# A change to a kernel

A Trainium2 kernel in Tile for eight cores. Each change is traced through the code before it is run; then its result is given, and at the end why.

## The inputs

From the reference program:

~~~python
kernel_name = 'mk_seq_preln_d1_jaxref_r8_5135a7'
~~~

The reference program's inputs, by name, type and shape, before any split over the cores:

~~~text
L0_attn_x: bfloat16 [32, 256, 128]
L0_attn_Wq: bfloat16 [128, 1024]
L0_attn_bq: bfloat16 [1024]
L0_attn_Wk: bfloat16 [128, 1024]
L0_attn_bk: bfloat16 [1024]
L0_attn_Wv: bfloat16 [128, 1024]
L0_attn_bv: bfloat16 [1024]
L0_attn_Wo: bfloat16 [1024, 128]
L0_attn_bo: bfloat16 [128]
L0_ffn_w_gate: bfloat16 [352, 128]
L0_ffn_w_up: bfloat16 [352, 128]
L0_ffn_w_down: bfloat16 [128, 352]
~~~

## The kernel

This version passes the check below.

~~~python
import contextlib
from concourse import bass, mybir
from concourse.kernels.custom_comms.operand import get_peer_info
from concourse.libnrt import PhysicalAddress
from concourse.replica_groups import logical_to_physical_core_id
F32 = mybir.dt.float32
BF = mybir.dt.bfloat16
FP16 = mybir.dt.float16
U16 = mybir.dt.uint16
ALU = mybir.AluOpType
ACTF = mybir.ActivationFunctionType
AX = mybir.AxisListType
OFF = 1.0 / 16.0
EPS = 1e-5
NB = 4
WS = 16.0
D = 128
HD = 1024
I = 352
NBLK_I = I // 16
NSEND = 8
JS = I // 8
FW = 2 * JS + 48
WR = 112
LEAD = 9000.0
GROUPS = [(0, 0, 2), (1, 0, 2), (2, 0, 2), (3, 0, 1), (3, 1, 1)]
LAT = {"PE": 0, "DVE": 127, "ACT": 120, "POOL": 110, "SP": 0, "DMA": 0, "NET": 0, "NOP": 0}
XLAT = 195
WINDOW = 200
LOAD = {"PE": 0, "DVE": 1.0, "ACT": 0.2, "POOL": 0, "SP": 0, "DMA": 0, "NET": 0, "NOP": 0}
class Plan:
    def __init__(self):
        self.ops, self.writers, self.lead, self.vlead = [], {}, 0.0, None
    def op(self, alts, r=(), w=(), alloc=None, free=(), at=0, mode=0):
        k = len(self.ops)
        lead = self.lead if self.vlead is None or alts[0][0] == "PE" else self.vlead
        deps = sorted({d for key in r for d in self.writers[key]})
        for key in w:
            self.writers.setdefault(key, []).append(k)
        self.ops.append(dict(alts=alts, deps=deps, alloc=alloc, free=free, at=at, lead=lead, w=w, mode=mode))
        return k
    def priorities(self):
        ops = self.ops
        n = len(ops)
        tail = [0.0] * n
        for k in reversed(range(n)):
            o = ops[k]
            a = o["alts"][0]
            tail[k] += a[1]
            for d in o["deps"]:
                e = ops[d]["alts"][0][0]
                tail[d] = max(tail[d], tail[k] + (LAT[e] if e == a[0] else XLAT))
        return [tail[k] + ops[k]["lead"] for k in range(n)]
    def schedule(self, nbanks, prio):
        ops = self.ops
        n = len(ops)
        lat = lambda a, b: LAT[a] if a == b else XLAT
        succ = [[] for _ in range(n)]
        for k, o in enumerate(ops):
            for d in o["deps"]:
                succ[d].append(k)
        left = [len(o["deps"]) for o in ops]
        pool = {k for k in range(n) if left[k] == 0}
        clock, banks, owner, order = {}, [0.0] * nbanks, {}, []
        self.busy = {}
        while pool:
            cand = []
            for k in pool:
                o = ops[k]
                t0 = o["at"]
                if o["alloc"]:
                    free = [x for x in banks if x is not None]
                    if not free:
                        continue
                    t0 = max(t0, min(free))
                pick = None
                for eng, dur, fn, *cond in o["alts"]:
                    if cond and (ops[cond[0][0]]["alt"] != 0) != cond[0][1]:
                        continue
                    t = max(t0, clock.get(eng, 0))
                    for d in o["deps"]:
                        t = max(t, ops[d]["end"] + lat(ops[d]["eng"], eng))
                    if eng == "PE":
                        dur = dur * (0.43 if t < 17000 else 0.53 if t < 38000 else 0.65)
                    cost = t + dur * (1 + LOAD[eng])
                    if pick is None or cost < pick[5]:
                        pick = (t, k, eng, t + dur, fn, cost)
                cand.append(pick)
            first = min(cand)
            best = min((c for c in cand if c[2] == first[2] and c[0] <= first[0] + WINDOW), key=lambda c: -prio[c[1]])
            t, k, eng, end, fn, _ = best
            o = ops[k]
            pool.discard(k)
            if o["alloc"]:
                i = min((x, i) for i, x in enumerate(banks) if x is not None)[1]
                banks[i] = None
                owner[o["alloc"]] = i
                o["bank"] = i
            o["end"], o["eng"], o["fn"], o["t0"] = end, eng, fn, t
            o["alt"] = [a[2] for a in o["alts"]].index(fn)
            self.busy[eng] = self.busy.get(eng, 0) + end - t
            if eng != "NOP":
                clock[eng] = end
            for key in o["free"]:
                banks[owner[key]] = end + XLAT
            order.append((t, len(order), k))
            for j in succ[k]:
                left[j] -= 1
                if left[j] == 0:
                    pool.add(j)
        assert len(order) == n
        return max(clock.values()), [(k, ops[k]["fn"], ops[k].get("bank")) for _, _, k in sorted(order)]
KCH = [(0, 128), (128, 128), (256, 96)]
def input_shard_spec():
    return {
        "L0_attn_x": (("core_a", "core_b", "hbm"), None, None),
        "L0_ffn_w_down": (("core_a", "core_b", "hbm"), None),
    }
def kernel(tc, ins, outs):
    nc = tc.nc
    with contextlib.ExitStack() as stack:
        cp = stack.enter_context(tc.tile_pool(name="const", bufs=1))
        banks = [
            stack.enter_context(tc.tile_pool(name="ps%d" % i, bufs=1, space=bass.MemoryType.PSUM)) for i in range(8)
        ]
        every = [cp.tile([128, 7, 2 * D], BF, name="every%d" % b) for b in range(NB)]
        wall = cp.tile([128, 8, FW], FP16, name="wall")
        cc = stack.enter_context(
            tc.collective(
                replica_groups=[list(range(8))], shared_outs=[e[:] for e in every] + [wall[:]], sems=NB + 1
            )
        )
        stack.enter_context(tc.manual_schedule())
        body(tc, ins, outs, cp, banks, every, wall, cc)
def body(tc, ins, outs, cp, banks, every, wall, cc):
    nc = tc.nc
    out = outs[0]
    x_in = ins["L0_attn_x"]
    P = Plan()
    op = P.op
    T = {}
    def sb(key, shape, dt=F32):
        T[key] = cp.tile(shape, dt, name=key)
        return T[key]
    def shared(key, shape, dt=F32):
        return T[key] if key in T else sb(key, shape, dt)
    sil = cp.tile([128, 1], F32, name="sil")
    nc.vector.memset(sil[:], 0.0)
    nc.scalar.activation(sil[:], sil[:], ACTF.Silu)
    wz = cp.tile([128, 512], BF, name="wz")
    nc.vector.memset(wz[:], 0.0)
    brow = cp.tile([128, 3, HD], BF, name="brow")
    for j in range(2):
        nc.vector.memset(brow[:, j, :], 0.0)
    for hf in range(2):
        nc.scalar.copy(brow[:, 2, hf * 512 : hf * 512 + 512], wz[:])
    orow = cp.tile([128, 128], BF, name="orow")
    nc.vector.memset(orow[:], 0.0)
    nc.vector.memset(orow[0:1, :], 1.0 / (128 * OFF))
    ident = cp.tile([128, 128], F32, name="ident")
    nc.gpsimd.memset(ident[:], 0.0)
    nc.gpsimd.affine_select(
        out=ident[:], in_=ident[:], compare_op=ALU.not_equal, fill=1.0, base=0,
        pattern=[[-1, 128]], channel_multiplier=1,
    )
    cmat = cp.tile([128, 128], BF, name="cmat")
    nc.vector.tensor_scalar(out=cmat[:], in0=ident[:], scalar1=-1.0 / 128, scalar2=None, op0=ALU.add)
    identb = cp.tile([128, 128], BF, name="identb")
    nc.vector.tensor_copy(identb[:], ident[:])
    identh = cp.tile([128, 128], FP16, name="identh")
    nc.vector.tensor_copy(identh[:], ident[:])
    mhalf = cp.tile([128, 16], F32, name="mhalf")
    nc.gpsimd.memset(mhalf[:], -0.5)
    x_sb = cp.tile([128, NB, 2, D], BF, name="x_sb")
    wk = cp.tile([D, HD], BF, name="wk")
    wv = cp.tile([D, HD], BF, name="wv")
    wq = cp.tile([D, HD], BF, name="wq")
    wo = cp.tile([128, 8, D], BF, name="wo")
    bo1 = cp.tile([128, D], BF, name="bo1")
    nc.gpsimd.memset(bo1[:], 0.0)
    nmb = cp.tile([128, NB * 2], F32, name="nmb")
    wl = cp.tile([128, I], BF, name="wl")
    wsend = cp.tile([128, FW], FP16, name="wsend")
    nc.gpsimd.memset(wl[:], 0.0)
    nc.gpsimd.memset(wsend[:], 0.0)
    xr = x_in.rearrange("b (p t) d -> p b t d", p=128)
    nc.sync.dma_start(out=x_sb[:], in_=xr)
    nc.scalar.dma_start(out=wk[:], in_=ins["L0_attn_Wk"][:, :])
    nc.sync.dma_start(out=brow[0:1, 0, :], in_=ins["L0_attn_bk"][None, :])
    nc.scalar.dma_start(out=wv[:], in_=ins["L0_attn_Wv"][:, :])
    nc.sync.dma_start(out=brow[0:1, 1, :], in_=ins["L0_attn_bv"][None, :])
    nc.sync.dma_start(out=wq[:], in_=ins["L0_attn_Wq"][:, :])
    nc.sync.dma_start(out=wo[:], in_=ins["L0_attn_Wo"].rearrange("(c p) o -> p c o", p=128))
    nc.sync.dma_start(out=brow[0:1, 2, :], in_=ins["L0_attn_bq"][None, :])
    nc.sync.dma_start(out=bo1[0:1, :], in_=ins["L0_attn_bo"][None, :])
    nc.sync.dma_start(out=wl[96:WR, :], in_=ins["L0_ffn_w_down"][:, :])
    pid = nc.sync.partition_id()
    for j, n in enumerate(("w_gate", "w_up")):
        w = ins["L0_ffn_" + n].rearrange("(b r k) d -> r k b d", r=8, k=2)
        for k in range(2):
            p0 = (2 * j + k) * NBLK_I
            nc.sync.dma_start(
                out=wl[p0 : p0 + NBLK_I, 0:D], in_=w[bass.ds(pid, 1), k, :, :].rearrange("r b d -> (r b) d")
            )
    def pe(cycles, fn, r, w, alloc=None, shape=None, dt=F32, free=(), mode=0):
        def run(i):
            if alloc:
                T[alloc] = banks[i].tile(shape, dt, name="bank")
            fn()
        op([("PE", cycles, run)], r, w, alloc=alloc, free=free, mode=mode)
    def claim(key, shape, r, w):
        def run(i):
            T[key] = banks[i].tile(shape, F32, name="bank")
        op([("PE", 0, run)], r, w, alloc=key)
    def act(dur, fn, r, w, free=()):
        op([("ACT", dur, lambda i: fn())], r, w, free=free)
    def dve(dur, fn, r, w, free=()):
        op([("DVE", dur, lambda i: fn())], r, w, free=free)
    def pool(dur, fn, r, w, free=()):
        op([("POOL", dur, lambda i: fn())], r, w, free=free)
    def evac(n, out, key, r, w, free=(), scale=None, engines="AD"):
        def on_act(i):
            o, p = out()
            if scale is None:
                nc.scalar.copy(o, p)
            else:
                nc.scalar.mul(o, p, scale)
        def on_dve(i):
            o, p = out()
            if scale is None:
                nc.vector.tensor_copy(o, p)
            else:
                nc.vector.tensor_scalar(out=o, in0=p, scalar1=scale, scalar2=None, op0=ALU.mult)
        alts = []
        if "A" in engines:
            alts.append(("ACT", 50 + 0.835 * n, on_act))
        if "D" in engines:
            alts.append(("DVE", 69 + 1.045 * n, on_dve))
        op(alts, r, w, free=free)
    def skip(i):
        return None
    def split_lo(n, view, hi, lo, t32, r, hkey, lkey, bank, scale=None):
        def on_act(i):
            if scale is None:
                nc.scalar.copy(t32, view())
            else:
                nc.scalar.mul(t32, view(), scale)
        def direct(i):
            if scale is None:
                nc.vector.tensor_tensor(out=lo, in0=view(), in1=hi, op=ALU.subtract)
            else:
                nc.vector.scalar_tensor_tensor(
                    out=lo, in0=view(), scalar=scale, in1=hi, op0=ALU.mult, op1=ALU.subtract
                )
        k = op([("NOP", 0, skip), ("ACT", 50 + 0.835 * n, on_act)], r, (lkey + "32",))
        op(
            [("DVE", 69 + 1.045 * n, direct, (k, False)), ("NOP", 0, skip, (k, True))],
            tuple(r) + (hkey, lkey + "32"), (lkey + "d",), free=(bank,),
        )
        op(
            [
                ("NOP", 0, skip, (k, False)),
                (
                    "POOL", 45 + 2.1 * n,
                    lambda i: nc.gpsimd.tensor_tensor(out=lo, in0=t32, in1=hi, op=ALU.subtract), (k, True),
                ),
            ], (hkey, lkey + "d"), (lkey,),
        )
    def tt(n, out, in0, in1, alu, r, w, ddur=None, engines="PD"):
        pdur, ddur = 55 + 2.2 * n, ddur or 69 + 1.045 * n
        on = lambda e: (lambda i: e.tensor_tensor(out=out, in0=in0, in1=in1, op=alu))
        alts = []
        if "D" in engines:
            alts.append(("DVE", ddur, on(nc.vector)))
        if "P" in engines:
            alts.append(("POOL", pdur, on(nc.gpsimd)))
        op(alts, r, w)
    for key, at in (
        ("x", 2500), ("wk", 3400), ("bk", 3400), ("wv", 4200), ("bv", 4200), ("wq", 5000), ("wo", 6400),
        ("bq", 6450), ("bo", 6500), ("wf", 11000), ("cm", 2200),
    ):
        op([("NOP", 0, lambda i: None)], w=(key,), at=at)
    def warm():
        w = T["warm"]
        for _ in range(8):
            nc.tensor.matmul(w[:], wz[:, 0:128], wz[:], start=True, stop=True)
    pe(4096, warm, (), ("warm",), alloc="warm", shape=[128, 512], free=("warm",))
    mv1 = cp.tile([128, NB * 2, 2], F32, name="mv1")
    wkh = cp.tile([D, HD], FP16, name="wkh")
    wkl = cp.tile([D, HD], FP16, name="wkl")
    wvc = cp.tile([D, HD], F32, name="wvc")
    wqT = cp.tile([128, 8, D], F32, name="wqT")
    wqh = cp.tile([128, 8, D], FP16, name="wqh")
    wql = cp.tile([128, 8, D], FP16, name="wql")
    def prep_wk(hf):
        sl = slice(hf * 512, hf * 512 + 512)
        k = "pwk%d" % hf
        def mm():
            nc.tensor.matmul(T[k][:], cmat[:], wk[:, sl], start=True, stop=False)
            nc.tensor.matmul(T[k][:], orow[:], brow[:, 0, sl], start=False, stop=True)
        pe(1024, mm, ("wk", "bk", "cm"), (k,), alloc=k, shape=[128, 512])
        evac(512, lambda: (wkh[:, sl], T[k][:]), k, (k,), ("wkh%d" % hf,), scale=WS)
        dve(
            602,
            lambda: nc.vector.scalar_tensor_tensor(
                out=wkl[:, sl], in0=T[k][:], scalar=WS, in1=wkh[:, sl], op0=ALU.mult, op1=ALU.subtract
            ),
            (k, "wkh%d" % hf), ("wkl%d" % hf,), free=(k,),
        )
    def prep_wv(hf):
        sl = slice(hf * 512, hf * 512 + 512)
        k = "pwv%d" % hf
        def mm():
            nc.tensor.matmul(T[k][:], cmat[:], wv[:, sl], start=True, stop=False)
            nc.tensor.matmul(T[k][:], orow[:], brow[:, 1, sl], start=False, stop=True)
        pe(1024, mm, ("wv", "bv", "cm"), (k,), alloc=k, shape=[128, 512])
        evac(512, lambda: (wvc[:, sl], T[k][:]), k, (k,), ("wvc%d" % hf,), free=(k,))
    def prep_wq():
        def half(hf):
            hs = slice(hf * 4, hf * 4 + 4)
            k = "pwq%d" % hf
            def mm():
                for c in range(4):
                    for a in range(2):
                        h = 4 * (hf * 2 + c // 2) + 2 * a + c % 2
                        o, hc = T[k][a * 64 : a * 64 + 64, c, :], slice(h * 64, h * 64 + 64)
                        nc.tensor.matmul(o, wq[:, hc], cmat[:], start=True, stop=False)
                        nc.tensor.matmul(o, brow[:, 2, hc], orow[:], start=False, stop=True)
            pe(1024, mm, ("wq", "bq", "cm"), (k,), alloc=k, shape=[128, 4, D], mode=1)
            evac(512, lambda: (wqh[:, hs, :], T[k][:]), None, (k,), ("wqh%d" % hf,))
            split_lo(
                512, lambda: T[k][:], wqh[:, hs, :], wql[:, hs, :], wqT[:, hs, :], (k,), "wqh%d" % hf, "wql%d" % hf, k
            )
        half(0)
        half(1)
    def quant_w():
        nb = NBLK_I
        mx = sb("wmx", [WR, nb])
        sc = sb("wsc", [WR, nb])
        rs = sb("wrs", [WR, nb])
        v = sb("wqv", [WR, I])
        v2 = sb("wqv2", [WR, I])
        c = sb("wqc", [WR, I])
        q = sb("wqq", [WR, I], FP16)
        blk = lambda a: a.rearrange("p (b j) -> p b j", j=16)
        src = blk(wl[0:WR, :])
        bc = lambda a, p0, p1, n: a[p0:p1, 0:n, None].broadcast_to([p1 - p0, n, 16])
        nc.gpsimd.memset(q[:], 0.0)
        dve(
            69 + 1.05 * I,
            lambda: nc.vector.tensor_reduce(out=mx[:], in_=src, axis=AX.X, op=ALU.max, apply_absolute_value=True),
            ("wf",), ("wmx",),
        )
        dve(
            94,
            lambda: nc.vector.tensor_scalar(
                out=sc[:], in0=mx[:], scalar1=1.0 / 6, scalar2=1e-12, op0=ALU.mult, op1=ALU.max
            ), ("wmx",), ("wsc",),
        )
        dve(69 + 6.25 * nb, lambda: nc.vector.reciprocal(rs[:], sc[:]), ("wsc",), ("wr0",))
        dve(
            206,
            lambda: nc.vector.tensor_scalar(
                out=rs[:], in0=rs[:], scalar1=1.0 - 2.0**-14, scalar2=None, op0=ALU.mult
            ), ("wr0",), ("wrs",),
        )
        tt(I, blk(v[:]), src, bc(rs, 0, WR, nb), ALU.mult, ("wrs", "wf"), ("wqv",))
        act(93 + 0.83 * I, lambda: nc.scalar.activation(c[:], v[:], ACTF.Abs, scale=2.0**22), ("wqv",), ("wqc",))
        dve(
            69 + 1.05 * I,
            lambda: nc.vector.scalar_tensor_tensor(
                out=v2[:], in0=c[:], scalar=1.5 * 2.0**22, in1=v[:], op0=ALU.max, op1=ALU.add
            ), ("wqc",), ("wqt",),
        )
        dve(
            69 + 1.05 * I,
            lambda: nc.vector.scalar_tensor_tensor(
                out=v[:], in0=c[:], scalar=1.5 * 2.0**22, in1=v2[:], op0=ALU.max, op1=ALU.subtract, reverse1=True
            ), ("wqt",), ("wqu",),
        )
        tt(D, blk(q[0:96, 0:D]), blk(v[0:96, 0:D]), bc(sc, 0, 96, 8), ALU.mult, ("wqu",), ("wq0",))
        tt(
            I, q[96:WR, :].rearrange("p (j b) -> p b j", j=16), blk(v[96:WR, :]), bc(sc, 96, WR, nb), ALU.mult,
            ("wqu",), ("wq1",), engines="D",
        )
        def mm():
            for ch, (c0, sz) in enumerate(KCH):
                nc.tensor.transpose(T["pwT"][0:sz, ch, :], q[:, c0 : c0 + sz], identh[0:WR, 0:WR])
        pe(340, mm, ("wq0", "wq1", "cm"), ("pwT",), alloc="pwT", shape=[128, 3, WR], dt=FP16)
        G2 = 2 * JS
        evac(G2, lambda: (wsend[:, 0:G2], T["pwT"][:, 0, 0:G2]), None, ("pwT",), ("ws0",))
        evac(
            32,
            lambda: (
                wsend[:, G2 : G2 + 32].rearrange("p (c o) -> p c o", c=2), T["pwT"][:, 0:2, 96:WR]
            ), None, ("pwT",), ("ws1",),
        )
        evac(16, lambda: (wsend[0:96, G2 + 32 : FW], T["pwT"][0:96, 2, 96:WR]), None, ("pwT",), ("ws2",))
        op([("NOP", 0, lambda i: None)], ("ws0", "ws1", "ws2"), ("wsF",), free=("pwT",))
        def go():
            n = cc.remote_dma_broadcast_einops(wall[:], wsend[:], remote_sem=cc.sems[NB], repeat="R p f -> S p R f")
            cc.wait_inc(cc.sems[NB], n, acquire=[wall[:]])
        pool(200, go, ("ws0", "ws1", "ws2"), ("wgo",))
        op([("NET", 3500, lambda i: None)], ("wgo",), ("wall",))
    wg8 = lambda j: wall[:, :, j * JS : j * JS + JS]
    wd8 = lambda c, sz: wall[0:sz, :, 2 * JS + 16 * c : 2 * JS + 16 * c + 16]
    st1 = cp.tile([128, NB * 2, 6], F32, name="st1")
    rstd1 = cp.tile([128, NB * 2], F32, name="rstd1")
    nb1 = cp.tile([128, NB * 2], F32, name="nb1")
    xs = x_sb[:].rearrange("p b t d -> p (b t) d")
    def ln1(b0, b1):
        sl = slice(b0 * 2, b1 * 2)
        n = (b1 - b0) * 2
        def stats(b):
            for i in (b * 2, b * 2 + 1):
                nc.vector.bn_stats(out=st1[:, i, :], in_=xs[:, i, :])
            for i in (b * 2, b * 2 + 1):
                nc.vector.bn_aggr(out=mv1[:, i, :], in_=st1[:, i, :])
        def moments(b):
            i0 = b * 2
            sm = sb("sm%d" % b, [128, 2])
            nbs = sb("nbs%d" % b, [128, 2])
            jk = shared("jk", [128, 2, D])
            def sums(_):
                for t in range(2):
                    nc.scalar.activation(
                        jk[:, t, :], xs[:, i0 + t, :], ACTF.Identity, accum_out=sm[:, t : t + 1]
                    )
            def means(_):
                nc.gpsimd.tensor_scalar(
                    out=nbs[:], in0=sm[:], scalar1=-(128.0**-1.5), scalar2=None, op0=ALU.mult
                )
                nc.gpsimd.tensor_scalar(
                    out=mv1[:, i0 : i0 + 2, 0], in0=sm[:], scalar1=1.0 / 128, scalar2=None, op0=ALU.mult
                )
            def squares(_):
                for t in range(2):
                    nc.scalar.activation(
                        jk[:, t, :], xs[:, i0 + t, :], ACTF.Square, bias=nbs[:, t : t + 1], scale=128.0**-0.5,
                        accum_out=mv1[:, i0 + t, 1:2],
                    )
            k = op([("DVE", 606, lambda _: stats(b)), ("ACT", 586, sums)], ("x", "rstd10"), ("sm%d" % b,))
            op([("NOP", 0, skip, (k, False)), ("POOL", 354, means, (k, True))], ("sm%d" % b,), ("nbs%d" % b,))
            op(
                [("NOP", 0, skip, (k, False)), ("ACT", 772, squares, (k, True))], ("nbs%d" % b,), ("mv1%d" % b0,)
            )
        for b in range(b0, b1):
            if b == 0:
                dve(606, lambda: stats(0), ("x",), ("mv10",))
            else:
                moments(b)
        def rs():
            nc.gpsimd.tensor_scalar(out=rstd1[:, sl], in0=mv1[:, sl, 1], scalar1=EPS, scalar2=None, op0=ALU.add)
            nc.gpsimd.tensor_tensor(out=rstd1[:, sl], in0=rstd1[:, sl], in1=mhalf[:, sl], op=ALU.pow)
        pool(630 + 160 * n, rs, ("mv1%d" % b0,), ("rstd1%d" % b0,))
        def nb():
            nc.gpsimd.tensor_tensor(out=nb1[:, sl], in0=nmb[:, sl], in1=rstd1[:, sl], op=ALU.mult)
            nc.gpsimd.tensor_scalar(out=nb1[:, sl], in0=nb1[:, sl], scalar1=OFF, scalar2=None, op0=ALU.add)
        op(
            [
                (
                    e, c,
                    lambda i, n=n: n.tensor_scalar(
                        out=nmb[:, sl], in0=mv1[:, sl, 0], scalar1=-1.0, scalar2=None, op0=ALU.mult
                    ),
                )
                for e, c, n in (("POOL", 182, nc.gpsimd),)
            ], ("mv1%d" % b0, "rstd1%d" % b0), ["nmb%d" % b for b in range(b0, b1)],
        )
        if b0:
            pool(440, nb, ["nmb%d" % b for b in range(b0, b1)], ["nb%d" % b for b in range(b0, b1)])
    def pre(b):
        B = str(b)
        xt = sb("xt" + B, [128, 2, D])
        xh = sb("xh" + B, [128, 2, D], FP16)
        xl = sb("xl" + B, [128, 2, D], FP16)
        xT = sb("xT" + B, [128, 4, D], FP16)
        gh = sb("gh" + B, [128, D], FP16)
        gl = sb("gl" + B, [128, D], FP16)
        if b == 0:
            for t in range(2):
                dve(
                    256,
                    lambda t=t: nc.vector.tensor_scalar(
                        out=xt[:, t, :], in0=x_sb[:, b, t, :], scalar1=mv1[:, t, 0:1], scalar2=rstd1[:, t : t + 1],
                        op0=ALU.subtract, op1=ALU.mult,
                    ), ("rstd10",), ("xt0",),
                )
            dve(
                202,
                lambda: nc.vector.tensor_scalar(out=xh[:], in0=xt[:], scalar1=OFF, scalar2=None, op0=ALU.add),
                ("xt0",), ("xh0",),
            )
            dve(
                337,
                lambda: nc.vector.scalar_tensor_tensor(
                    out=xl[:], in0=xt[:], scalar=OFF, in1=xh[:], op0=ALU.add, op1=ALU.subtract
                ), ("xh0",), ("xl0",),
            )
        else:
            for t in range(2):
                i = b * 2 + t
                def on_act(_, t=t, i=i):
                    nc.scalar.activation(
                        xt[:, t, :], x_sb[:, b, t, :], ACTF.Identity, bias=nb1[:, i : i + 1], scale=rstd1[:, i : i + 1]
                    )
                def on_dve(_, t=t, i=i):
                    nc.vector.tensor_scalar(
                        out=xt[:, t, :], in0=x_sb[:, b, t, :], scalar1=rstd1[:, i : i + 1], scalar2=nb1[:, i : i + 1],
                        op0=ALU.mult, op1=ALU.add,
                    )
                op([("ACT", 387, on_act), ("DVE", 256, on_dve)], ("nb" + B,), ("xt" + B,))
            op(
                [
                    ("DVE", 202, lambda _: nc.vector.tensor_copy(xh[:], xt[:])),
                    ("POOL", 336, lambda _: nc.gpsimd.tensor_copy(xh[:], xt[:])),
                    ("ACT", 306, lambda _: nc.scalar.copy(xh[:], xt[:])),
                ], ("xt" + B,), ("xh" + B,),
            )
            tt(256, xl[:], xt[:], xh[:], ALU.subtract, ("xt" + B, "xh" + B), ("xl" + B,))
        def gram():
            n = 0
            for a, c in ((xh, xh), (xh, xl), (xl, xh)):
                for t in range(2):
                    nc.tensor.matmul(T["pG" + B][:], a[:, t, :], c[:, t, :], start=(n == 0), stop=(n == 5))
                    n += 1
        pe(768, gram, ("xh" + B, "xl" + B), ("pG" + B,), alloc="pG" + B, shape=[128, D])
        evac(128, lambda: (gh[:], T["pG" + B][:]), None, ("pG" + B,), ("gh" + B,))
        dve(
            202, lambda: nc.vector.tensor_tensor(out=gl[:], in0=T["pG" + B][:], in1=gh[:], op=ALU.subtract),
            ("pG" + B, "gh" + B), ("gl" + B,), free=("pG" + B,),
        )
        def tr():
            for t in range(2):
                nc.tensor.transpose(T["pX" + B][:, t, :], xh[:, t, :], identh[:])
                nc.tensor.transpose(T["pX" + B][:, 2 + t, :], xl[:, t, :], identh[:])
        pe(512, tr, ("xh" + B, "xl" + B, "cm"), ("pX" + B,), alloc="pX" + B, shape=[128, 4, D], dt=FP16)
        evac(512, lambda: (xT[:], T["pX" + B][:]), None, ("pX" + B,), ("xT" + B,), free=("pX" + B,))
    def attn(b):
        B = str(b)
        gh, gl = T["gh" + B], T["gl" + B]
        u = [sb("u%d_" % hf + B, [128, 512]) for hf in range(2)]
        zh = [sb("zh%d_" % hf + B, [128, 4, D], FP16) for hf in range(2)]
        zl = [sb("zl%d_" % hf + B, [128, 4, D], FP16) for hf in range(2)]
        z = [sb("z%d_" % hf + B, [128, 4, D]) for hf in range(2)]
        kv32 = sb("kv32" + B, [128, 8, 64])
        kvh = sb("kvh" + B, [128, 8, 64], FP16)
        kvl = sb("kvl" + B, [128, 8, 64], FP16)
        mh = sb("mh" + B, [128, D + 1], FP16)
        m32 = sb("m32" + B, [128, D])
        msum = sb("msum" + B, [128, 1])
        nrm = sb("nrm" + B, [128, 1])
        ml = sb("ml" + B, [128, D], FP16)
        def stU(hf):
            k = "pU%d_" % hf + B
            sl = slice(hf * 512, hf * 512 + 512)
            def mm():
                nc.tensor.matmul(T[k][:], gh[:], wkh[:, sl], start=True, stop=False)
                nc.tensor.matmul(T[k][:], gh[:], wkl[:, sl], start=False, stop=False)
                nc.tensor.matmul(T[k][:], gl[:], wkh[:, sl], start=False, stop=True)
            pe(1536, mm, ("gh" + B, "gl" + B, "wkh%d" % hf, "wkl%d" % hf), (k,), alloc=k, shape=[128, 512])
            evac(512, lambda: (u[hf][:], T[k][:]), None, (k,), ("u%d_" % hf + B,), free=(k,), scale=1.0 / WS)
        kK = "pK" + B
        def stK(hf):
            def mm():
                for i in range(8):
                    h = hf * 8 + i
                    r = (h // 2 % 2) * 64
                    nc.tensor.matmul(
                        T[kK][r : r + 64, h // 4 * 2 + h % 2, :], u[hf][:, i * 64 : i * 64 + 64], wvc[:, h * 64 : h * 64 + 64],
                        start=True, stop=True,
                    )
            r = ("u%d_" % hf + B, "wvc%d" % hf)
            if hf == 0:
                pe(1024, mm, r, (kK + "0",), alloc=kK, shape=[128, 8, 64], mode=1)
            else:
                pe(1024, mm, r + (kK + "0",), (kK,), mode=1)
        def stZ():
            k0, k1 = "pZ0" + B, "pZ1" + B
            claim(k0, [128, 4, D], ("kvh" + B,), (k0 + "a",))
            def mm():
                zp = (T[k0], T[k1])
                for i in range(4):
                    for n, (kv, wt) in enumerate(((kvh, wqh), (kvh, wql), (kvl, wqh))):
                        for a in range(2):
                            for r in range(2):
                                j = 2 * i + a
                                rr = slice(r * 64, r * 64 + 64)
                                nc.tensor.matmul(
                                    zp[r][a * 64 : a * 64 + 64, i, :], kv[rr, j, :], wt[rr, j, :],
                                    start=(n == 0), stop=(n == 2),
                                )
            pe(
                1536, mm, ("kvh" + B, "kvl" + B, k0 + "a", "wqh0", "wqh1", "wql0", "wql1"), (k0, k1), alloc=k1,
                shape=[128, 4, D], mode=2,
            )
            for hf, k in ((0, k0), (1, k1)):
                H = "%d_" % hf + B
                evac(512, lambda hf=hf, k=k: (zh[hf][:], T[k][:]), None, (k,), ("zh" + H,))
                split_lo(
                    512, lambda k=k: T[k][:], zh[hf][:], zl[hf][:], z[hf][:], (k,), "zh" + H, "zl" + H, k
                )
        def stM(hf):
            k = "pM" + B
            def mm():
                if hf == 0:
                    nc.tensor.matmul(T[k][:], orow[:], bo1[:], start=True, stop=False)
                for i in range(4):
                    nc.tensor.matmul(T[k][:], zh[hf][:, i, :], wo[:, 2 * i + hf, :], start=False, stop=False)
                    nc.tensor.matmul(
                        T[k][:], zl[hf][:, i, :], wo[:, 2 * i + hf, :], start=False, stop=(hf * 4 + i == 7)
                    )
            r = ("zh%d_" % hf + B, "zl%d_" % hf + B, "wo")
            if hf == 0:
                r = r + ("bo",)
                pe(1152, mm, r, (k + "0",), alloc=k, shape=[128, D])
            else:
                pe(1024, mm, r + (k + "0",), (k,))
        stU(0)
        stU(1)
        stK(0)
        stK(1)
        evac(512, lambda: (kvh[:], T[kK][:]), None, (kK,), ("kvh" + B,), scale=0.125)
        split_lo(
            512, lambda: T[kK][:], kvh[:], kvl[:], kv32[:], (kK,), "kvh" + B, "kvl" + B, kK, scale=0.125
        )
        stZ()
        stM(0)
        stM(1)
        act(
            251, lambda: nc.scalar.activation(m32[:], T["pM" + B][:], ACTF.Identity, accum_out=msum[:]),
            ("pM" + B,), ("m32" + B,), free=("pM" + B,),
        )
        def means(e):
            def run(i):
                e.tensor_scalar(out=nrm[:], in0=msum[:], scalar1=-1.0 / 128, scalar2=None, op0=ALU.mult)
                e.tensor_scalar(out=mh[:, D : D + 1], in0=msum[:], scalar1=1.0 / 128, scalar2=None, op0=ALU.mult)
            return run
        op([("DVE", 130, means(nc.vector)), ("POOL", 352, means(nc.gpsimd))], ("m32" + B,), ("nrm" + B,))
        op(
            [
                (
                    "ACT", 293,
                    lambda i: nc.scalar.activation(mh[:, 0:D], m32[:], ACTF.Identity, bias=nrm[:]),
                ),
                (
                    "DVE", 196,
                    lambda i: nc.vector.tensor_scalar(
                        out=mh[:, 0:D], in0=m32[:], scalar1=nrm[:], scalar2=None, op0=ALU.add
                    ),
                ),
            ], ("nrm" + B,), ("mh" + B,),
        )
        dve(
            263,
            lambda: nc.vector.scalar_tensor_tensor(
                out=ml[:], in0=m32[:], scalar=nrm[:], in1=mh[:, 0:D], op0=ALU.add, op1=ALU.subtract
            ), ("mh" + B,), ("ml" + B,),
        )
    orr = out.rearrange("(r b) (p t) d -> b p r (t d)", r=8, p=128)
    def ffn(g, b, t0, nt):
        B, G = str(b), "_%d" % g
        ts = slice(t0, t0 + nt)
        xT, mh, ml = T["xT" + B], T["mh" + B], T["ml" + B]
        W = nt * D
        kA = "pA" + G
        xc = sb("xc" + G, [128, nt, D])
        sq = shared("sq", [128, D])
        ss = sb("ss" + G, [128, nt])
        m2 = sb("m2" + G, [128, nt])
        def mmA():
            for t in range(nt):
                o = T[kA][:, t, :]
                nc.tensor.matmul(o, xT[:, t0 + t, :], mh[:], start=True, stop=False)
                o = T[kA][:, t, 0:D]
                nc.tensor.matmul(o, identb[:], x_sb[:, b, t0 + t, :], start=False, stop=False)
                nc.tensor.matmul(o, xT[:, 2 + t0 + t, :], mh[:, 0:D], start=False, stop=False)
                nc.tensor.matmul(o, xT[:, t0 + t, :], ml[:], start=False, stop=True)
        pe(
            514 * nt, mmA, ("xT" + B, "mh" + B, "ml" + B), (kA,), alloc=kA, shape=[128, nt, D + 1]
        )
        nm = nmb[:, b * 2 + t0 : b * 2 + t0 + nt]
        def center(t):
            def on_act(i):
                nc.scalar.activation(xc[:, t, :], T[kA][:, t, 0:D], ACTF.Identity, bias=nm[:, t : t + 1])
            def on_dve(i):
                nc.vector.tensor_scalar(
                    out=xc[:, t, :], in0=T[kA][:, t, 0:D], scalar1=nm[:, t : t + 1], scalar2=None, op0=ALU.add
                )
            op([("ACT", 251, on_act), ("DVE", 258, on_dve)], (kA, "nmb" + B), ("xc" + G, "xc%d" % t + G))
            act(
                293, lambda: nc.scalar.activation(sq[:], xc[:, t, :], ACTF.Square, accum_out=ss[:, t : t + 1]),
                ("xc%d" % t + G,), ("ss" + G,),
            )
        for t in range(nt):
            center(t)
        def m2_act(i):
            for t in range(nt):
                nc.scalar.activation(
                    m2[:, t : t + 1], T[kA][:, t, D : D + 1], ACTF.Identity, bias=mv1[:, b * 2 + t0 + t, 0:1]
                )
        op(
            [
                ("DVE", 75, lambda i: nc.vector.tensor_tensor(out=m2[:], in0=T[kA][:, :, D], in1=nm, op=ALU.subtract)),
                ("ACT", 145 * nt, m2_act),
            ], (kA, "nmb" + B), ("m2" + G,),
        )
        op([("NOP", 0, lambda i: None)], ("xc" + G, "m2" + G), ("fA" + G,), free=(kA,))
        rstd2 = sb("rstd2" + G, [128, nt])
        def rst():
            nc.gpsimd.tensor_scalar(
                out=rstd2[:], in0=ss[:], scalar1=36.0 / 128, scalar2=36 * EPS, op0=ALU.mult, op1=ALU.add
            )
            nc.gpsimd.tensor_tensor(out=rstd2[:], in0=rstd2[:], in1=mhalf[:, 0:nt], op=ALU.pow)
        pool(630 + 160 * nt, rst, ("ss" + G,), ("rstd2" + G,))
        nb = nt * 8
        f4 = lambda a: a[:].rearrange("p t (b j) -> p (t b) j", j=16)
        fb = lambda a: a[:].rearrange("p t b -> p (t b)")
        bb = lambda a: fb(a)[:, :, None].broadcast_to([128, nb, 16])
        mx = sb("mx" + G, [128, nt, 8])
        dve(
            69 + 1.05 * W,
            lambda: nc.vector.tensor_reduce(out=fb(mx), in_=f4(xc), axis=AX.X, op=ALU.max, apply_absolute_value=True),
            ("xc" + G,), ("mx" + G,),
        )
        rbc = rstd2[:, :, None].broadcast_to([128, nt, 8])
        sc = sb("sc" + G, [128, nt, 8])
        r0 = sb("r0" + G, [128, nt, 8])
        rs = sb("rs" + G, [128, nt, 8])
        if nt == 1:
            dve(
                133,
                lambda: nc.vector.tensor_scalar(
                    out=sc[:, 0, :], in0=mx[:, 0, :], scalar1=rstd2[:], scalar2=1e-12, op0=ALU.mult, op1=ALU.max
                ), ("mx" + G, "rstd2" + G), ("sc" + G,),
            )
        else:
            dve(
                85, lambda: nc.vector.tensor_tensor(out=sc[:], in0=mx[:], in1=rbc, op=ALU.mult),
                ("mx" + G, "rstd2" + G), ("s0" + G,),
            )
            dve(
                77, lambda: nc.vector.tensor_scalar(out=sc[:], in0=sc[:], scalar1=1e-12, scalar2=None, op0=ALU.max),
                ("s0" + G,), ("sc" + G,),
            )
        dve(69 + 6.25 * nb, lambda: nc.vector.reciprocal(r0[:], sc[:]), ("sc" + G,), ("r0" + G,))
        dve(
            85,
            lambda: nc.vector.scalar_tensor_tensor(
                out=rs[:], in0=r0[:], scalar=6.0, in1=rbc, op0=ALU.mult, op1=ALU.mult
            ), ("r0" + G,), ("rs" + G,),
        )
        xn = sb("xn" + G, [128, nt, D])
        tt(W, f4(xn), f4(xc), bb(rs), ALU.mult, ("rs" + G,), ("xn" + G,))
        c_ = sb("c_" + G, [128, nt, D])
        act(93 + 0.83 * W, lambda: nc.scalar.activation(c_[:], xn[:], ACTF.Abs, scale=2.0**22), ("xn" + G,), ("c_" + G,))
        t1 = xn
        t2 = t1
        big = 1.5 * 2.0**22
        def pool_round(alu, first, second):
            def run(i):
                nc.gpsimd.tensor_scalar(out=c_[:], in0=c_[:], scalar1=big, scalar2=None, op0=ALU.max)
                nc.gpsimd.tensor_tensor(out=t1[:], in0=first[:], in1=second[:], op=alu)
            return run
        op(
            [
                (
                    "DVE", 69 + 1.05 * W,
                    lambda i: nc.vector.scalar_tensor_tensor(
                        out=t1[:], in0=c_[:], scalar=big, in1=xn[:], op0=ALU.max, op1=ALU.add
                    ),
                ),
                ("POOL", 215 + 4.6 * W, pool_round(ALU.add, xn, c_)),
            ], ("c_" + G,), ("t1" + G,),
        )
        op(
            [
                (
                    "DVE", 69 + 1.05 * W,
                    lambda i: nc.vector.scalar_tensor_tensor(
                        out=t2[:], in0=c_[:], scalar=big, in1=t1[:], op0=ALU.max, op1=ALU.subtract, reverse1=True
                    ),
                ),
                ("POOL", 215 + 4.6 * W, pool_round(ALU.subtract, t1, c_)),
            ], ("t1" + G,), ("t2" + G,),
        )
        xq = sb("xq" + G, [128, nt, D], FP16)
        tt(W, f4(xq), f4(t2), bb(sc), ALU.mult, ("t2" + G,), ("xq" + G,))
        def mmT():
            for t in range(nt):
                nc.tensor.transpose(T["pQ" + G][:, t, :], xq[:, t, :], identh[:])
        pe(128 * nt, mmT, ("xq" + G,), ("pQ" + G,), alloc="pQ" + G, shape=[128, nt, D], dt=FP16)
        xqT = sb("xqT" + G, [128, nt, D], FP16)
        evac(W, lambda: (xqT[:], T["pQ" + G][:]), None, ("pQ" + G,), ("xqT" + G,), free=("pQ" + G,))
        h = sb("h" + G, [128, nt, I])
        def gate_up(t):
            kg, ku, ks = "pg%d" % t + G, "pu%d" % t + G, "sg%d" % t + G
            pe(
                352, lambda: nc.tensor.matmul(
                    T[kg][:].rearrange("p (r j) -> p r j", r=8), xqT[:, t, :], wg8(0), start=True, stop=True
                ),
                ("xqT" + G, "wall"), (kg,), alloc=kg, shape=[128, I],
            )
            pe(
                352, lambda: nc.tensor.matmul(
                    T[ku][:].rearrange("p (r j) -> p r j", r=8), xqT[:, t, :], wg8(1), start=True, stop=True
                ),
                ("xqT" + G, "wall"), (ku,), alloc=ku, shape=[128, I],
            )
            sg = sb(ks, [128, I])
            act(344, lambda: nc.scalar.activation(sg[:], T[kg][:], ACTF.Silu), (kg,), (ks,), free=(kg,))
            ub = h[:, t, :]
            k = op([("NOP", 0, skip), ("ACT", 344, lambda i: nc.scalar.copy(ub, T[ku][:]))], (ku,), ("e" + ku,))
            op(
                [
                    (
                        "DVE", 435,
                        lambda i: nc.vector.tensor_tensor(out=h[:, t, :], in0=sg[:], in1=T[ku][:], op=ALU.mult),
                        (k, False),
                    ),
                    ("NOP", 0, skip, (k, True)),
                ], (ku, ks, "e" + ku), ("hd%d" % t + G,), free=(ku,),
            )
            op(
                [
                    ("NOP", 0, skip, (k, False)),
                    (
                        "POOL", 883, lambda i: nc.gpsimd.tensor_tensor(out=h[:, t, :], in0=sg[:], in1=ub, op=ALU.mult),
                        (k, True),
                    ),
                ], ("hd%d" % t + G, ks), ("h" + G,),
            )
        for t in range(nt):
            gate_up(t)
        nbi = nt * NBLK_I
        hmx = sb("hmx" + G, [128, nt, NBLK_I])
        dve(
            69 + 1.05 * nt * I,
            lambda: nc.vector.tensor_reduce(
                out=hmx[:], in_=h[:].rearrange("p t (j b) -> p t b j", j=16), axis=AX.X, op=ALU.max,
                apply_absolute_value=True,
            ), ("h" + G,), ("hmx" + G,),
        )
        hsc = sb("hsc" + G, [128, nt, NBLK_I])
        dve(
            92,
            lambda: nc.vector.tensor_scalar(
                out=hsc[:], in0=hmx[:], scalar1=2.0**14 / 6, scalar2=1e-12 * 2.0**14, op0=ALU.mult, op1=ALU.max
            ), ("hmx" + G,), ("hsc" + G,),
        )
        hrs = sb("hrs" + G, [128, nt, NBLK_I])
        dve(69 + 6.25 * nbi, lambda: nc.vector.reciprocal(hrs[:], hsc[:]), ("hsc" + G,), ("hrs" + G,))
        hsb = sb("hsb" + G, [128, nt, NBLK_I], BF)
        op(
            [
                ("DVE", 92, lambda i: nc.vector.tensor_copy(hsb[:], hsc[:])),
                ("POOL", 150, lambda i: nc.gpsimd.tensor_copy(hsb[:], hsc[:])),
                ("ACT", 130, lambda i: nc.scalar.copy(hsb[:], hsc[:])),
            ], ("hsc" + G,), ("hsb" + G,),
        )
        hv = sb("hv" + G, [128, nt, I], FP16)
        ht = hb = hv
        bc = lambda a: a[:, :, None, :].broadcast_to([128, nt, 16, NBLK_I])
        v4 = lambda a: a[:].rearrange("p t (j b) -> p t j b", j=16)
        hq = hv[:].bitcast(BF)
        for t in range(nt):
            tt(I + 15, v4(hv)[:, t], v4(h)[:, t], bc(hrs)[:, t], ALU.mult, ("hrs" + G,), ("hv" + G,), ddur=435)
        dve(
            69 + 0.26 * nt * I,
            lambda: nc.vector.tensor_scalar(
                out=ht[:].bitcast(U16), in0=hv[:].bitcast(U16), scalar1=256.0, scalar2=None, op0=ALU.add
            ), ("hv" + G,), ("ht" + G,),
        )
        dve(
            69 + 0.26 * nt * I,
            lambda: nc.vector.tensor_scalar(
                out=hb[:].bitcast(U16), in0=ht[:].bitcast(U16), scalar1=0xFE00, scalar2=None, op0=ALU.bitwise_and
            ), ("ht" + G,), ("hb" + G,),
        )
        for t in range(nt):
            tt(
                I + 15, v4(hq)[:, t], v4(hb)[:, t], bc(hsb)[:, t], ALU.mult, ("hb" + G, "hsb" + G), ("hq" + G,),
                ddur=252,
            )
        def mmH():
            for t in range(nt):
                for c, (c0, sz) in enumerate(KCH):
                    nc.tensor.transpose(T["pH" + G][0:sz, t, c, :], hq[:, t, c0 : c0 + sz], identb[:])
        pe(384 * nt, mmH, ("hq" + G,), ("pH" + G,), alloc="pH" + G, shape=[128, nt, 3, D], dt=BF)
        hT = sb("hT" + G, [128, nt, 3, D], BF)
        evac(256 * nt, lambda: (hT[:, :, 0:2, :], T["pH" + G][:, :, 0:2, :]), None, ("pH" + G,), ("hTa" + G,))
        evac(
            128 * nt, lambda: (hT[0:96, :, 2, :], T["pH" + G][0:96, :, 2, :]), None, ("pH" + G,), ("hT" + G,),
        )
        op([("NOP", 0, lambda i: None)], ("hTa" + G, "hT" + G), ("hTb" + G,), free=("pH" + G,))
        def mmD():
            for t in range(nt):
                for c, (c0, sz) in enumerate(KCH):
                    nc.tensor.matmul(
                        T["pD" + G][:, t, :].rearrange("p (r o) -> p r o", r=8), hT[0:sz, t, c, :], wd8(c, sz),
                        start=(c == 0), stop=(c == 2),
                    )
        pe(384 * nt, mmD, ("hTb" + G, "wall"), ("pD" + G,), alloc="pD" + G, shape=[128, nt, D])
        if "mine" + B not in T:
            sb("mine" + B, [128, 2, D], BF)
        mine = T["mine" + B]
        x2 = sb("x2" + G, [128, nt, D])
        tt(
            W, x2[:], xc[:], m2[:, :, None].broadcast_to([128, nt, D]), ALU.add, ("xc" + G, "m2" + G), ("x2" + G,)
        )
        dve(
            69 + 1.045 * W,
            lambda: nc.vector.tensor_tensor(out=mine[:, ts], in0=T["pD" + G][:], in1=x2[:], op=ALU.add),
            ("pD" + G, "x2" + G), ("mine" + B,), free=("pD" + G,),
        )
    def send(b):
        flat = T["mine%d" % b][:].rearrange("p t d -> p (t d)")
        def go():
            nc.scalar.dma_start(out=orr[b, :, 0, :], in_=flat)
            for arm in tc.SwitchCoreId([mybir.EngineType.Pool, mybir.EngineType.SP]):
                rank = arm.logical % 8
                if rank == 0:
                    cc.wait_entry_barrier(synchronizes=[every[b][:]])
                    cc.wait_inc(cc.sems[b], 7 * NSEND, acquire=[every[b][:]])
                    nc.sync.dma_start(out=orr[b, :, 1:8, :], in_=every[b][:])
                else:
                    phys = logical_to_physical_core_id(arm.logical - rank, arm.node_id_4)
                    peer = get_peer_info(arm.pa, PhysicalAddress.from_phys(phys, node_id=arm.pa.node_id))
                    mask, n = 0, 0
                    for e in range(16):
                        bit = 1 << ((e + 4) % 16)
                        if n < NSEND and peer.peer_dma_mask & bit:
                            mask, n = mask | bit, n + 1
                    cc.remote_dma(
                        every[b][:, rank - 1, :], flat, remote_sem=cc.sems[b],
                        pid=peer.peer_pid, routing_id=peer.peer_routing_id, dma_engine_mask=mask,
                    )
        op([("POOL", 300, lambda i: go())], ("mine%d" % b,), ())
    P.lead = (NB + 2) * LEAD
    ln1(0, 1)
    P.lead = (NB - 2) * LEAD
    ln1(1, NB)
    P.lead = (NB - 1) * LEAD
    for b in range(NB):
        P.lead = (NB - 1 - b) * LEAD
        pre(b)
    P.lead = (NB - 1) * LEAD
    prep_wk(0)
    prep_wk(1)
    prep_wv(0)
    prep_wv(1)
    prep_wq()
    quant_w()
    for b in range(NB):
        P.lead = (NB - 1 - b) * LEAD
        P.vlead = NB * LEAD
        attn(b)
        P.vlead = None
    for g, (b, t0, nt) in enumerate(GROUPS):
        P.lead = (NB - 1 - b) * LEAD
        ffn(g, b, t0, nt)
    for b in range(NB):
        P.lead = (NB - 1 - b) * LEAD
        send(b)
    for _, fn, i in P.schedule(8, P.priorities())[1]:
        fn(i)
~~~

## The check

Each version is built for the chip and then run in the instruction-level simulator with its race detector on. The run must end, and the outputs must be finite and agree with the reference within bounds. A version can fail by a data race, a semaphore race, a deadlock, NaN or inf, wrong values, a read of memory that it has not written, or a refusal by the build. The simulator fills memory that was never written with NaN and refuses most reads of bytes that still belong to an earlier tile. Tile gives a tile its slot at its first write; tiles of one tag take their slots in the order in which the code first writes them, while other ready work may be reordered; a deadlock over slots is found when the kernel is built.

## Change 1, to the kernel above

~~~diff
--- before.py
+++ after.py
@@ -166,9 +166,9 @@
     cmat = cp.tile([128, 128], BF, name="cmat")
     nc.vector.tensor_scalar(out=cmat[:], in0=ident[:], scalar1=-1.0 / 128, scalar2=None, op0=ALU.add)
     identb = cp.tile([128, 128], BF, name="identb")
-    nc.vector.tensor_copy(identb[:], ident[:])
+    nc.scalar.copy(identb[:], ident[:])
     identh = cp.tile([128, 128], FP16, name="identh")
-    nc.vector.tensor_copy(identh[:], ident[:])
+    nc.scalar.copy(identh[:], ident[:])
     mhalf = cp.tile([128, 16], F32, name="mhalf")
     nc.gpsimd.memset(mhalf[:], -0.5)
     x_sb = cp.tile([128, NB, 2, D], BF, name="x_sb")
@@ -184,7 +184,8 @@
     nc.gpsimd.memset(wl[:], 0.0)
     nc.gpsimd.memset(wsend[:], 0.0)
     xr = x_in.rearrange("b (p t) d -> p b t d", p=128)
-    nc.sync.dma_start(out=x_sb[:], in_=xr)
+    nc.sync.dma_start(out=x_sb[:, 0:1], in_=xr[:, 0:1])
+    nc.sync.dma_start(out=x_sb[:, 1:NB], in_=xr[:, 1:NB])
     nc.scalar.dma_start(out=wk[:], in_=ins["L0_attn_Wk"][:, :])
     nc.sync.dma_start(out=brow[0:1, 0, :], in_=ins["L0_attn_bk"][None, :])
     nc.scalar.dma_start(out=wv[:], in_=ins["L0_attn_Wv"][:, :])
@@ -276,7 +277,7 @@
             alts.append(("POOL", pdur, on(nc.gpsimd)))
         op(alts, r, w)
     for key, at in (
-        ("x", 2500), ("wk", 3400), ("bk", 3400), ("wv", 4200), ("bv", 4200), ("wq", 5000), ("wo", 6400),
+        ("x0", 2100), ("x", 2700), ("wk", 3400), ("bk", 3400), ("wv", 4200), ("bv", 4200), ("wq", 5000), ("wo", 6400),
         ("bq", 6450), ("bo", 6500), ("wf", 11000), ("cm", 2200),
     ):
         op([("NOP", 0, lambda i: None)], w=(key,), at=at)
@@ -446,7 +447,7 @@
             )
         for b in range(b0, b1):
             if b == 0:
-                dve(606, lambda: stats(0), ("x",), ("mv10",))
+                dve(606, lambda: stats(0), ("x0",), ("mv10",))
             else:
                 moments(b)
         def rs():
@@ -713,6 +714,18 @@
             )
             nc.gpsimd.tensor_tensor(out=rstd2[:], in0=rstd2[:], in1=mhalf[:, 0:nt], op=ALU.pow)
         pool(630 + 160 * nt, rst, ("ss" + G,), ("rstd2" + G,))
+        rt = sb("rt" + G, [128, nt])
+        op(
+            [
+                (
+                    e, c,
+                    lambda i, n=n: n.tensor_scalar(
+                        out=rt[:], in0=rstd2[:], scalar1=6e12, scalar2=None, op0=ALU.mult
+                    ),
+                )
+                for e, c, n in (("POOL", 152, nc.gpsimd), ("DVE", 62, nc.vector))
+            ], ("rstd2" + G,), ("rt" + G,),
+        )
         nb = nt * 8
         f4 = lambda a: a[:].rearrange("p t (b j) -> p (t b) j", j=16)
         fb = lambda a: a[:].rearrange("p t b -> p (t b)")
@@ -743,12 +756,18 @@
                 77, lambda: nc.vector.tensor_scalar(out=sc[:], in0=sc[:], scalar1=1e-12, scalar2=None, op0=ALU.max),
                 ("s0" + G,), ("sc" + G,),
             )
-        dve(69 + 6.25 * nb, lambda: nc.vector.reciprocal(r0[:], sc[:]), ("sc" + G,), ("r0" + G,))
+        dve(
+            77,
+            lambda: nc.vector.tensor_scalar(
+                out=r0[:], in0=mx[:], scalar1=1e-30, scalar2=1.0 / 6, op0=ALU.max, op1=ALU.mult
+            ), ("mx" + G,), ("rm" + G,),
+        )
+        dve(69 + 6.25 * nb, lambda: nc.vector.reciprocal(r0[:], r0[:]), ("rm" + G,), ("r0" + G,))
         dve(
             85,
-            lambda: nc.vector.scalar_tensor_tensor(
-                out=rs[:], in0=r0[:], scalar=6.0, in1=rbc, op0=ALU.mult, op1=ALU.mult
-            ), ("r0" + G,), ("rs" + G,),
+            lambda: nc.vector.tensor_tensor(
+                out=rs[:], in0=r0[:], in1=rt[:, :, None].broadcast_to([128, nt, 8]), op=ALU.min
+            ), ("r0" + G, "rt" + G), ("rs" + G,),
         )
         xn = sb("xn" + G, [128, nt, D])
         tt(W, f4(xn), f4(xc), bb(rs), ALU.mult, ("rs" + G,), ("xn" + G,))
@@ -785,7 +804,7 @@
             ], ("t1" + G,), ("t2" + G,),
         )
         xq = sb("xq" + G, [128, nt, D], FP16)
-        tt(W, f4(xq), f4(t2), bb(sc), ALU.mult, ("t2" + G,), ("xq" + G,))
+        tt(W, f4(xq), f4(t2), bb(sc), ALU.mult, ("t2" + G, "sc" + G), ("xq" + G,))
         def mmT():
             for t in range(nt):
                 nc.tensor.transpose(T["pQ" + G][:, t, :], xq[:, t, :], identh[:])
~~~

### Trace

1. The hunks, in order.
 - `identb` and `identh` are now written by `nc.scalar.copy` instead of `nc.vector.tensor_copy`, both from `ident`.
 - The load of `x_sb` is split into `x_sb[:, 0:1]` and `x_sb[:, 1:NB]`, both on the sync queue.
 - The plan gains the key `"x0"` at 2100, and `"x"` moves to 2700.
 - `stats(0)` now depends on `"x0"`.
 - `ffn` gets a tile `rt` ([128, nt], F32) holding 6e12·`rstd2`, on POOL or DVE.
 - `r0` is now max(`mx`, 1e-30)/6 under the key `"rm"`, then its reciprocal in place. `rs` is the minimum of `r0` and the broadcast `rt`.
 - The op that makes `xq` lists `"sc"` among its reads.

2. Identity copies. `ident` is made by `nc.gpsimd.memset` and `affine_select`, both written above the copies. ScalarE reads and writes SBUF, and the outputs are [128, 128] in BF and FP16 from values 0 and 1, exact in both. Does anything read `identb` or `identh` before these writes? The readers are `tr()` (`identh[:]`), the weight transposes, `mmA`, `mmT` and `mmH`, all emitted by the final loop after the whole setup. Tile draws the cross-engine waits from the tile accesses. The neighbours on the ACT queue are the two `brow` copies before and the `wk` and `wv` DMA issues after. The latter only start later, since `ident` comes from GpSimd, which waits on nothing from ACT, so no cycle forms.

3. Split load. `xr` is "p b t d" with shape [128, 4, 2, 128]. `xr[:, 0:1]` is [128, 1, 2, 128] and matches `x_sb[:, 0:1]`; `xr[:, 1:NB]` is [128, 3, 2, 128] and matches `x_sb[:, 1:4]`. Together they cover blocks 0 to 3 once, with no overlap and no gap.
 The Trainium skill says two DMAs on one queue are not ordered in completion. Could a consumer see the second piece unfinished? `stats(0)` reads `xs[:, 0, :]` and `xs[:, 1, :]`, which are block 0. `moments(1)` reads `xs[:, 2, :]` and `xs[:, 3, :]`, which are block 1; `moments(3)` ends at index 7, block 3. All are instructions on the tile `x_sb` emitted after both DMAs, so Tile makes each wait for the DMA whose bytes it reads. The time stamps 2100 and 2700 only steer the order; they replace no wait.

4. Plan keys. `op` looks up `self.writers[key]` at registration, so a missing key would raise KeyError. `"x0"` is registered in the loop over `(key, at)`, before `ln1(0, 1)` runs. Does `"x0"` collide with a key made from a prefix and a block number? The prefixes give `"xt0"`, `"xh0"`, `"xl0"` and `"xT0"`; none is `"x0"`. `"x"` still has its writer and is still read by `moments`. For the FFN keys, `"rstd2" + G` is written by the `pool(..., rst, ...)` line just above the `rt` op; `"mx" + G` is registered before `"rm" + G`; `"rm"` before `"r0"`; `"rt"` and `"r0"` before `"rs"`; and `"sc"` before `"xq"`. No collision appears.

5. Order in the emitted stream. An op enters the ready pool only when `left[j] == 0`, and its start is at least the end of each dependency, so the sort by (t, index) keeps dependencies in order. For group 0 (nt = 2): `xc` → `mx` → `rm` → `r0` → `rs`, with `ss` → `rstd2` → `rt` → `rs`. `rs` therefore reads a written `r0` and a written `rt`.
 The old chain ordered `sc` ahead of `xq` through `r0`. Now `rs` no longer depends on `sc`. Could `xq` be emitted before `sc`? The added `"sc" + G` closes it. With nt = 2 that key is written by the second op, which itself reads `"s0"`, so both steps come first. Group 3 (nt = 1) has a single `sc` op under the same key.

6. Arithmetic. `rstd2` is (36·ss/128 + 36·EPS)^-0.5, one sixth of the usual inverse deviation. Before, `sc` = max(mx·rstd2, 1e-12) and `rs` = 6·rstd2/`sc`, which equals min(6/mx, 6e12·rstd2). Now `r0` = 1/(max(mx, 1e-30)/6) = 6/mx, and `rs` = min(6/mx, `rt`), with `rt` = 6e12·rstd2. These agree apart from rounding.
 At mx = 0, r0 is 6e30, finite in FP32. With ss = 0, rstd2 is about 52.7 and `rt` about 3.2e14, also finite; the minimum picks `rt` and `xn` is 0.

7. Does the changed rounding of `rs` break the quantizer? The largest element has |xn| near 6, possibly 6.0000005. There `c_` is about 6·2^22, between 2^24 and 2^25, where the FP32 step is 2. Adding xn and subtracting the same maximum gives 6 again. At the other midpoints a last-bit difference can flip an element only when it lies within an ulp or so of the midpoint, which happened equally with the older product. The output scale is still `sc`, unchanged. No systematic error arises.

8. Operand legality. The `rt` op is `tensor_scalar` over SBUF with one immediate, legal on GpSimd and VectorE; the two alternatives carry separate lambdas with `n=n` bound, so `.index(fn)` distinguishes them. `r0` and `mx` are both [128, nt, 8]. `rt[:, :, None].broadcast_to([128, nt, 8])` has the same form as `rbc`. All operands start at partition 0. The in-place reciprocal reads and writes identical addresses element by element. The VectorE neighbours `rm` → `r0` → `rs` are read-after-write pairs on one engine, which the Trainium skill says need a semaphore; Tile supplies it.

9. Space and banks. `rt` adds five tiles of at most 32 padded bytes, 160 per partition. Adding the const pool from the shapes gives about 206,000 bytes, with the per-block attention tiles near 70,000 and the FFN tiles near 59,000. The usable amount on the skill's figure is about 212,992, so over 5 KiB remains.
 No PSUM tile or `free` changed. The schedule is recomputed and bank assignment may shift. A bank is handed out only after the op listing it in `free` has been placed, so an early reuse is excluded. Whether the ready pool could be left with only bank-hungry ops cannot be run by hand, but the number of claims and their frees stay as they were.

10. Collective part. `send`, `go` and the semaphores `cc.sems` are untouched. The two scheduled ops that send still depend on `mine` and on `ws0` to `ws2`.

11. Weighing. No certain fault was found. The riskiest new access is the read of `sc` in the `xq` product, since `rs` no longer carries that dependency; `("t2" + G, "sc" + G)` closes it. The next is `rt` in `rs`, closed by `("r0" + G, "rt" + G)`. What remains is a small chance that the reshuffled schedule meets a bank shortage. The forecast is a pass.

Verdict before the run: it passes the check (chance of passing: 90 in 100).

### Result

The version passed the check.

## Why change 1 passed

A near version read memory that it had not written, or went out of bounds:

~~~text
concourse.bass_interp.WorkerFailure: Worker process crashed during simulation: 1 (exit code 1), 2 (exit code 1), 3 (exit code 1), 4 (exit code 1), 5 (exit code 1), 6 (exit code 1), 7 (exit code 1), 8 (exit code 1)
Worker 1 raised RuntimeError: Attempt to read data for sbuf tensor sc_1_330 (id: 159) accessed memory that's uninitialized
(The other workers' errors are in this exception's `raised`, and on stderr.)
~~~

From that version to this one:

~~~diff
--- before.py
+++ after.py
@@ -805,5 +805,5 @@
         )
         xq = sb("xq" + G, [128, nt, D], FP16)
-        tt(W, f4(xq), f4(t2), bb(sc), ALU.mult, ("t2" + G,), ("xq" + G,))
+        tt(W, f4(xq), f4(t2), bb(sc), ALU.mult, ("t2" + G, "sc" + G), ("xq" + G,))
         def mmT():
             for t in range(nt):
~~~

The easiest place to break is the read of `sc` in the product that makes `xq`. In the passing kernel that read was ordered without being named: the reciprocal read `sc[:]` under `("sc" + G,)`, `rs` read `r0`, and `xn`, `c_`, `t1` and `t2` followed. The change takes `r0` from `mx`, so nothing on the path to `t2` waits for `sc` any longer.

The kernel emits its instructions in the order that `Plan.schedule` computes from the registered keys. An op without the key can be emitted ahead of the writer, and the dependency tracker then has no earlier write to wait for. `("t2" + G, "sc" + G)` restores the order; for nt = 2 the key is written by the second `sc` op, which itself reads `"s0"`, so both steps come first.

The near version differs only in lacking `"sc" + G` there. Its run stopped with `sbuf tensor sc_1_330` "accessed memory that's uninitialized". The name fits the group 1 tile, `"sc" + G` with G = `_1`, and its only other reader there, the in-place maximum, is ordered by `"s0"`; so the read is this product, emitted before the `sc` ops of that group. The rule comes from the code and the message: a read of a tile that another op of the plan writes is ordered behind that write only by the keys its op lists and by the chain of ops behind them.

On a chip. No chip run of this version is shown, and a pass in the simulator leaves that open.

The trace in hindsight. The forecast was right. Step 5 decided it: it saw that `rs` no longer carries `sc` and closed the read with the added key.

Step 9 gives "about 206,000 bytes" without a sum, but the shapes, padded to 32 bytes, bear it out: 206,048 bytes per partition, with 70,016 for the per-block attention tiles and 59,168 for the per-group FFN tiles. Its five `rt` tiles at 32 bytes, 160 in all, are right too.

Step 10 miscounts: it speaks of two scheduled ops that send, but the plan registers five, one `send` for each of the four blocks and one for the weights. Its point that their dependencies are unchanged holds.

Step 9 left open whether the recomputed schedule could run short of banks; the pass settles that for this build. Step 7's doubt about rounding near midpoints is settled for the check's inputs only.

To carry over. When a change to a hand-scheduled plan takes a tile off a dependency chain, check every later reader of that tile for a key that its writer registers, the last writer where it is written in place.
